# A change to a kernel

A Trainium2 kernel in Tile. Each change is traced through the code before it is run; then its result is given, and at the end why.

## The inputs

From the reference program:

~~~python
kernel_name = 'mk_cond_resid_d1_seqx_r2_f48a25'
_drawn_inputs = setup_inputs
def setup_inputs(seed: int=0):
    np.random.seed(seed)
    _w = jnp.asarray
    def _rec_inputs():
        import jax
        import jax.numpy as jnp
        _rk = jax.random.key(seed)
        x = -7.109e-05 + 0.9999 * jax.random.normal(jax.random.fold_in(_rk, 1), (128, 128, 512), jnp.float32)
        _lenS = 128 - jax.random.randint(jax.random.fold_in(_rk, 7), (128,), 0, max(1, 128 // 4) + 1, jnp.int32)
        _lenS2 = 128 - jax.random.randint(jax.random.fold_in(_rk, 8), (128,), 0, max(1, 128 // 4) + 1, jnp.int32)
        itok_B_0_8 = jax.random.randint(jax.random.fold_in(_rk, 11), (128,), 0, 9, jnp.int32)
        return (x, itok_B_0_8)
    x, itok_B_0_8 = _rec_inputs()
    def _L0_cond_setup():
        import jax, jax.numpy as jnp
        import numpy as np
        LN_EPS = 1e-05
        key = jax.random.key(seed)
        ks = jax.random.split(key, 8)
        B, S, H, A, L = (32, 1024, 512, 128, 10)
        return {'hidden_states': jax.random.normal(ks[0], (B, S, H), dtype=jnp.float32), 'language_ids': jax.random.randint(ks[1], (B,), 0, L, dtype=jnp.int64), 'W1': jax.random.normal(ks[2], (L, H, A), dtype=jnp.float32) * (1.0 / np.sqrt(H)), 'b1': jnp.zeros((L, A), dtype=jnp.float32), 'W2': jax.random.normal(ks[3], (L, A, H), dtype=jnp.float32) * (1.0 / np.sqrt(A)), 'b2': jnp.zeros((L, H), dtype=jnp.float32), 'gamma': jnp.ones((L, H), dtype=jnp.float32), 'beta': jnp.zeros((L, H), dtype=jnp.float32)}
    _L0_cond_all = _L0_cond_setup()
    _L0_cond_in = {k: v for k, v in _L0_cond_all.items() if k in ('W1', 'b1', 'W2', 'b2', 'gamma', 'beta')}
    del _L0_cond_all
    return {'x': x, 'itok_B_0_8': itok_B_0_8, 'L0_cond_W1': _L0_cond_in['W1'], 'L0_cond_b1': _L0_cond_in['b1'], 'L0_cond_W2': _L0_cond_in['W2'], 'L0_cond_b2': _L0_cond_in['b2'], 'L0_cond_gamma': _L0_cond_in['gamma'], 'L0_cond_beta': _L0_cond_in['beta']}
def setup_inputs(seed=0):
    import zlib
    import numpy as np
    out = dict(_drawn_inputs(seed))
    spreads = {'L0_cond_b1': (0.0, 0.1),
     'L0_cond_b2': (0.0, 0.1),
     'L0_cond_gamma': (1.0, 0.2),
     'L0_cond_beta': (0.0, 0.1)}
    factors = {}
    for name, (base, spread) in spreads.items():
        noise = np.random.default_rng([zlib.crc32(name.encode()), seed]).standard_normal(out[name].shape)
        drawn = base * np.exp(spread * noise) if base else spread * noise
        out[name] = jnp.asarray(drawn.astype(out[name].dtype))
    for name, factor in factors.items():
        out[name] = (out[name] * factor).astype(out[name].dtype)
    return out
~~~

## The kernel

This version passes the check below.

~~~python
from contextlib import ExitStack
import concourse.bass as bass
import concourse.tile as tile
from concourse import mybir
from concourse.masks import make_identity
from concourse._compat import with_exitstack
FP = mybir.dt.float32
BF = mybir.dt.bfloat16
I32 = mybir.dt.int32
AF = mybir.ActivationFunctionType
ALU = mybir.AluOpType
ET = mybir.EngineType
PSUM = bass.MemoryType.PSUM
P = 128
G = 4
EPS = 1e-5
BY_ID = 40
RING = 7
U = 2
@with_exitstack
def cond_resid_kernel(ctx: ExitStack, tc: tile.TileContext, x, itok, W1, b1, W2, b2, gamma, beta, out):
    nc = tc.nc
    B, S, H = x.shape
    L, _, A = W1.shape
    KC = H // P
    NG = B // G
    assert S == P and A == P and B % G == 0 and H % P == 0
    behind = mybir.DependencyInfo(mybir.DependencyClass.NoSync, mybir.DependencyReason.DATA)
    last = {}
    def keep(ins):
        engine = ins.ins.engine
        if engine in last:
            tc.add_manual_dep(ins.ins, last[engine], behind, reason="kept order")
        last[engine] = ins.ins.name
        return ins
    const = ctx.enter_context(tc.tile_pool(name="const", bufs=1))
    xp = ctx.enter_context(tc.tile_pool(name="xp", bufs=4))
    rp = ctx.enter_context(tc.tile_pool(name="rp", bufs=4))
    op = ctx.enter_context(tc.tile_pool(name="op", bufs=5))
    tp = ctx.enter_context(tc.tile_pool(name="tp", bufs=2))
    wp = ctx.enter_context(tc.tile_pool(name="wp", bufs=RING))
    st = ctx.enter_context(tc.tile_pool(name="st", bufs=6))
    p_x = ctx.enter_context(tc.tile_pool(name="p_x", bufs=1, space=PSUM))
    p_h = ctx.enter_context(tc.tile_pool(name="p_h", bufs=1, space=PSUM))
    p_s = ctx.enter_context(tc.tile_pool(name="p_s", bufs=1, space=PSUM))
    p_y = ctx.enter_context(tc.tile_pool(name="p_y", bufs=5, space=PSUM))
    xs = {}
    E = B - 5
    def load_x(g):
        t = xp.tile([P, G, H], FP, tag="x", name=f"x_{g}")
        keep(nc.sync.dma_start(out=t, in_=x[g * G : (g + 1) * G].rearrange("b s h -> s b h")))
        xs[g] = t
    def xb(b):
        return xs[b // G][:, b % G, :]
    rows = rp.tile([P, H], FP, tag="r", name="rows")
    b1r = const.tile([L, A], FP, name="b1r")
    w1 = const.tile([P, L, KC, A], FP, name="w1")
    w2 = const.tile([P, L * H], FP, name="w2")
    beta_b = const.tile([P, L * H], FP, name="beta_b")
    gamma_b = const.tile([P, L * H], FP, name="gamma_b")
    b2_b = const.tile([P, L * H], FP, name="b2_b")
    for g in range(3):
        xs[g] = xp.tile([P, G, H], FP, tag="x", name=f"x_{g}")
    def load_part(lo, hi):
        dst = xs[lo // G][:, lo % G : lo % G + hi - lo, :]
        keep(nc.sync.dma_start(out=dst, in_=x[lo:hi].rearrange("b s h -> s b h")))
    lang = const.tile([L, B + 1], I32, name="lang")
    keep(nc.sync.dma_start(out=lang[:, 0:B], in_=itok.rearrange("(o b) -> o b", o=1).to_broadcast([L, B])))
    keep(nc.scalar.dma_start(out=rows[0:L, :], in_=gamma))
    load_part(0, 1)
    keep(nc.scalar.dma_start(out=rows[L : 2 * L, :], in_=b2))
    load_part(1, 2)
    keep(nc.scalar.dma_start(out=b2_b[0:1, :], in_=b2.rearrange("(o l) h -> o (l h)", o=1)))
    load_part(2, 4)
    beta_rows = rp.tile([P, H], FP, tag="r", name="beta_rows")
    nc.gpsimd.memset(beta_rows, 0.0)
    for q in range(4):
        keep(nc.sync.dma_start(out=beta_rows[32 * q : 32 * q + L, :], in_=beta))
    keep(nc.scalar.dma_start(out=b1r, in_=b1))
    warm = const.tile([P, 1], FP, name="warm")
    keep(nc.vector.memset(warm, 1.0))
    keep(nc.scalar.activation(warm, warm, AF.Abs_reciprocal_sqrt))
    def load_w1(k):
        keep(
            nc.sync.dma_start(out=w1[:, :, k, :], in_=W1[:, k * P : (k + 1) * P, :].rearrange("l p a -> p l a"))
        )
    ones = const.tile([P, P], BF, name="ones")
    nc.gpsimd.memset(ones, 1.0)
    ident = const.tile([P, P], FP, name="ident")
    make_identity(nc, ident)
    weight = const.tile([L, B + 1], I32, name="weight")
    nc.gpsimd.iota(weight, [[-16, B + 1]], base=16 * B, channel_multiplier=-1)
    nc.gpsimd.iota(lang[:, B : B + 1], [[0, 1]], base=0, channel_multiplier=1)
    count = const.tile([L, L + 1], FP, name="count")
    nc.gpsimd.iota(count[:, 0:L], [[1, L]], base=0, channel_multiplier=0, allow_small_or_imprecise_dtypes=True)
    nc.gpsimd.iota(count[:, L : L + 1], [[0, 1]], base=0, channel_multiplier=1, allow_small_or_imprecise_dtypes=True)
    own = count[:, L : L + 1]
    eps = const.tile([P, 1], FP, name="eps")
    nc.gpsimd.memset(eps, EPS)
    R = 2 * L
    parts = const.tile([P, H], BF, name="parts")
    keep(nc.vector.memset(parts.bitcast(mybir.dt.uint32), 0))
    pick = const.tile([96, R], BF, name="pick")
    both = st.tile([P, R], FP, tag="both", name="both", bufs=1)[:96, :]
    keep(nc.vector.tensor_tensor(both, ident[:96, 0:R], ident[:96, 32 : 32 + R], ALU.add))
    keep(nc.vector.tensor_tensor(pick, both, ident[:96, 64 : 64 + R], ALU.add))
    keep(nc.vector.tensor_scalar(pick[:, 0:L], pick[:, 0:L], -0.5, None, ALU.mult))
    lids, w1s = {}, {}
    wrap = st.tile([L, B], I32, tag="wrap", name="wrap", bufs=1)
    keep(nc.vector.tensor_scalar(wrap, lang[:, 0:B], 0, L, ALU.is_lt, ALU.mult))
    keep(nc.vector.tensor_tensor(lang[:, 0:B], lang[:, 0:B], wrap, ALU.add))
    keep(nc.vector.tensor_scalar(lang[:, 0:B], lang[:, 0:B], 0, L - 1, ALU.max, ALU.min))
    seen = st.tile([L, B + 1], FP, tag="seen", name="seen", bufs=1)
    first = st.tile([L, 1], FP, tag="first", name="first", bufs=1)
    rank = st.tile([L, 1], FP, tag="rank", name="rank", bufs=1)
    above = st.tile([L, L], FP, tag="above", name="above", bufs=1)
    place = st.tile([L, L], FP, tag="place", name="place", bufs=1)
    own_of = st.tile([L, B], FP, tag="own", name="own_of", bufs=1)
    slots = const.tile([1, L + B], I32, name="slots")
    keep(nc.vector.scalar_tensor_tensor(seen, lang, own, weight, ALU.is_equal, ALU.mult))
    keep(nc.vector.tensor_reduce(first, seen, mybir.AxisListType.X, ALU.max))
    left = rp.tile([P, H], FP, tag="r", name="left")
    def rank_languages():
        order = p_s.tile([P, H], FP, tag="s", name="order")
        keep(nc.tensor.matmul(order[:L, 0:L], lhsT=first.to_broadcast([L, L]), rhs=ident[:L, :L], start=True, stop=True))
        keep(nc.vector.tensor_copy(parts[0:R, :], rows[0:R, :]))
        keep(nc.vector.tensor_scalar(above, order[:L, 0:L], first, None, ALU.is_gt, ALU.add, accum_out=rank))
        keep(nc.vector.tensor_scalar(own_of, lang[:, 0:B], own, None, ALU.is_equal))
        keep(nc.vector.tensor_scalar(place, count[:, 0:L], rank, None, ALU.is_equal))
        keep(nc.tensor.matmul(order[:1, L : 2 * L], lhsT=own, rhs=place, start=True, stop=True))
        keep(nc.tensor.matmul(order[:1, 2 * L : 2 * L + B], lhsT=rank, rhs=own_of, start=True, stop=True))
        keep(nc.vector.tensor_tensor(left[32 : 32 + R, :], rows[0:R, :], parts[0:R, :], ALU.subtract))
        keep(nc.vector.tensor_copy(slots, order[:1, L : 2 * L + B]))
    def rest_of_parts():
        keep(nc.vector.tensor_copy(parts[32 : 32 + R, :], left[32 : 32 + R, :]))
        keep(nc.vector.tensor_tensor(left[64 : 64 + R, :], left[32 : 32 + R, :], parts[32 : 32 + R, :], ALU.subtract))
        keep(nc.vector.tensor_copy(parts[64 : 64 + R, :], left[64 : 64 + R, :]))
    def values(src, engine, top):
        loads, vals = nc.values_load_multi_w_load_instructions(
            src,
            engines=[engine],
            min_val=0,
            max_val=top,
            skip_runtime_bounds_check_because="clamped, or counted, on the chip to 0..L-1 above",
        )
        for ins in loads:
            keep(ins)
        return vals
    def lid(b, engine):
        g = b // G
        if (g, engine) not in lids:
            lids[g, engine] = values(lang[0:1, g * G : (g + 1) * G], engine, L - 1)
        return lids[g, engine][b % G]
    def slot(b):
        if b < L:
            if ("slot", b) not in lids:
                lids["slot", b] = values(slots[0:1, L + b : L + b + 1], ET.PE, b)
            v = lids["slot", b]
            return v[0] if isinstance(v, (tuple, list)) else v
        g = b // G
        if ("slots", g) not in lids:
            lids["slots", g] = values(slots[0:1, L + g * G : L + (g + 1) * G], ET.PE, L - 1)
        return lids["slots", g][b % G]
    def load_by_id(b):
        w1s[b] = wp.tile([P, KC, A], FP, tag="w1s", name=f"w1s_{b}")
        src = W1[bass.ds(lid(b, ET.SP), 1)].rearrange("o (p k) a -> p (o k a)", k=KC)
        keep(nc.sync.dma_start(out=w1s[b].rearrange("p k a -> p (k a)"), in_=src))
    perm = []
    def load_slot(j):
        if j == 0:
            v = lid(0, ET.SP)
        else:
            if not perm:
                perm.extend(values(slots[0:1, 1:L], ET.SP, L - 1))
            v = perm[j - 1]
        src = W2[bass.ds(v, 1)].rearrange("o a h -> a (o h)")
        keep(nc.sync.dma_start(out=w2[:, j * H : (j + 1) * H], in_=src))
    load_by_id(0)
    load_slot(0)
    load_by_id(1)
    load_by_id(2)
    b1T = const.tile([P, L], FP, name="b1T")
    def transpose_b1():
        b1p = p_h.tile([P, P], FP, tag="h", name="b1p")
        keep(nc.tensor.transpose(b1p[:, :L], b1r, ident[:L, :L]))
        keep(nc.vector.tensor_copy(b1T, b1p[:, :L]))
    def spread_gamma(r):
        row = p_y.tile([P, H], FP, tag="y", name=f"row_{r}")
        pick_r = pick[:, r : r + 1].to_broadcast([96, P])
        keep(nc.tensor.matmul(row, lhsT=pick_r, rhs=parts[:96, :], start=True, stop=True))
        keep(nc.scalar.copy(gamma_b[:, r * H : (r + 1) * H], row))
    def spread_beta(lo, hi):
        for r in range(lo, hi):
            keep(nc.vector.stream_shuffle(beta_b[:, r * H : (r + 1) * H], beta_rows, [r] * 32))
    def spread_b2(lo, hi):
        cols = slice(lo * H, hi * H)
        keep(nc.gpsimd.partition_broadcast(b2_b[:, cols], b2_b[0:1, cols]))
    xT, hT, rs, os, ys, ssqs, nmeans, rstds = {}, {}, {}, {}, {}, {}, {}, {}
    phs, pxs, sums = {}, {}, {}
    def b2_by_matmul(b):
        return b < 4 or b == B - 1
    def b2_by_vector(b):
        return 8 <= b < B - 8 and (b % 4 == 1 if b < 24 else b % 16 in (1, 6, 11) or b % 32 == 30)
    def stage_w1(b):
        w1s[b] = wp.tile([P, KC, A], FP, tag="w1s", name=f"w1s_{b}")
        src = w1.rearrange("p l k a -> p (l k a)")[:, bass.ds(lid(b, ET.Activation) * (KC * A), KC * A)]
        keep(nc.scalar.copy(w1s[b].rearrange("p k a -> p (k a)"), src))
    def transpose_x(b):
        pxs[b] = p_x.tile([P, KC, P], FP, tag="xT", name=f"pxT_{b}")
        for k in range(KC):
            if b < BY_ID:
                cols = xb(b).rearrange("s (p k) -> s k p", k=KC)[:, k, :]
            else:
                cols = xb(b)[:, k * P : (k + 1) * P]
            keep(nc.tensor.transpose(pxs[b][:, k, :], cols, ident))
    def copy_xT(b):
        xT[b] = tp.tile([P, KC, P], FP, tag="xT", name=f"xT_{b}")
        keep(nc.scalar.copy(xT[b], pxs.pop(b)))
    def add_b2(b):
        if not b2_by_matmul(b) and not b2_by_vector(b):
            rs[b] = rp.tile([P, H], FP, tag="r", name=f"r_{b}")
            v = lid(b, ET.Pool)
            keep(nc.gpsimd.tensor_tensor(rs[b], xb(b), b2_b[:, bass.ds(v * H, H)], ALU.add))
    def add_beta(b):
        g, j = divmod(b, 2)
        if j == 0:
            os[g] = op.tile([P, 2, H], FP, tag="o", name=f"o_{g}")
        v = lid(b, ET.Pool)
        keep(nc.gpsimd.tensor_tensor(os[g][:, j, :], xb(b), beta_b[:, bass.ds(v * H, H)], ALU.add))
    def down(b):
        phs[b] = p_h.tile([P, P], FP, tag="h", name=f"ph_{b}")
        for k in range(KC):
            keep(
                nc.tensor.matmul(
                    phs[b], lhsT=w1s[b][:, k, :], rhs=xT[b][:, k, :], start=(k == 0), stop=(k == KC - 1)
                )
            )
        del xT[b], w1s[b]
    def relu(b):
        hT[b] = tp.tile([P, P], FP, tag="hT", name=f"hT_{b}", bufs=6)
        keep(nc.scalar.activation(hT[b], phs.pop(b), AF.Relu, bias=b1T[:, bass.ds(lid(b, ET.Activation), 1)]))
    def up(b):
        v = slot(b)
        ys[b] = p_y.tile([P, H], FP, tag="y", name=f"py_{b}")
        m = b2_by_matmul(b)
        if m:
            pick_b = pick[:, bass.ds(lid(b, ET.PE) + L, 1)].to_broadcast([96, P])
            keep(nc.tensor.matmul(ys[b], lhsT=pick_b, rhs=parts[:96, :], start=True, stop=False))
        keep(nc.tensor.matmul(ys[b], lhsT=hT[b], rhs=w2[:, bass.ds(v * H, H)], start=not m, stop=True))
        del hT[b]
    def col(tiles, b):
        return tiles[b // 2][:, b % 2 : b % 2 + 1]
    def vector_b2(b):
        if b2_by_vector(b):
            v = lid(b, ET.DVE)
            keep(nc.vector.tensor_tensor(ys[b], ys[b], b2_b[:, bass.ds(v * H, H)], ALU.add))
    def residual(b):
        r = rs.pop(b) if b in rs else xb(b)
        if b % 2 == 0:
            sums[b // 2] = st.tile([P, 2], FP, tag="sum", name=f"sum_{b // 2}")
        keep(
            nc.vector.scalar_tensor_tensor(ys[b], ys[b], 1.0, r, ALU.mult, ALU.add, accum_out=col(sums, b))
        )
    def negative_means(g):
        nmeans[g] = st.tile([P, 2], FP, tag="nmean", name=f"nmean_{g}")
        keep(
            nc.vector.scalar_tensor_tensor(
                nmeans[g], sums[g], -1.0 / H, ys[2 * g][:, 0:2], ALU.mult, ALU.bypass
            )
        )
    def scalar_means(g):
        nmeans[g] = st.tile([P, 2], FP, tag="nmean", name=f"nmean_{g}")
        keep(nc.scalar.activation(nmeans[g], sums[g], AF.Copy, scale=-1.0 / H))
    def square(b):
        g, j = divmod(b, 2)
        if j == 0:
            ssqs[g] = st.tile([P, 2], FP, tag="ssq", name=f"ssq_{g}")
        sq = tp.tile([P, H], FP, tag="sq", name=f"sq_{b}")
        keep(
            nc.scalar.activation(
                sq, ys[b], AF.Square, bias=col(sums, b), scale=-float(H), accum_out=col(ssqs, b)
            )
        )
    H3 = float(H) ** 3
    def root(ssq, t):
        keep(nc.scalar.activation(t, ssq, AF.Abs_reciprocal_sqrt, bias=eps, scale=1.0 / H3))
    def newton(n, ssq, t, u):
        if n == 1:
            keep(nc.vector.scalar_tensor_tensor(u, ssq, EPS * H3, t, ALU.add, ALU.mult))
        else:
            keep(nc.vector.scalar_tensor_tensor(u, u, 1.0 / H3, t, ALU.mult, ALU.mult))
    def newton_3(rstd, t, u):
        keep(nc.vector.scalar_tensor_tensor(rstd, u, -3.0, t, ALU.add, ALU.mult))
    parts_of = {}
    def of_pair(g):
        if g not in parts_of:
            parts_of[g] = p_s.tile([P, 2], FP, tag="s", name=f"root_{g}"), st.tile([P, 2], FP, tag="part", name=f"part_{g}")
        return parts_of[g]
    def deviation(g):
        root(ssqs[g], of_pair(g)[0])
    def rstd(g, n):
        t, u = of_pair(g)
        if n < 3:
            newton(n, ssqs[g], t, u)
        else:
            rstds[g] = st.tile([P, 2], FP, tag="rstd", name=f"rstd_{g}")
            newton_3(rstds[g], t, u)
            del ssqs[g], parts_of[g]
    def scale(b):
        v = lid(b, ET.DVE)
        keep(
            nc.vector.scalar_tensor_tensor(
                ys[b], ys[b], col(nmeans, b), gamma_b[:, bass.ds(v * H, H)], ALU.add, ALU.mult
            )
        )
    def finish(b):
        g, j = divmod(b, 2)
        o = os[g][:, j, :]
        keep(
            nc.vector.scalar_tensor_tensor(o, ys.pop(b), rstds[g][:, j : j + 1], o, ALU.mult, ALU.add)
        )
    def store(g):
        keep(nc.sync.dma_start(out=out[2 * g : 2 * g + 2].rearrange("b s h -> s b h"), in_=os.pop(g)))
        del rstds[g]
    def on(b):
        return 0 <= b < B
    shifts = {}
    def of_one(b):
        if -b not in parts_of:
            pool, tag = {E + 3: (p_h, "h"), E + 4: (p_x, "xT")}.get(b, (p_s, "s"))
            parts_of[-b] = pool.tile([P, 1], FP, tag=tag, name=f"root_of_{b}"), st.tile([P, 1], FP, tag="part", name=f"part_of_{b}")
        return parts_of[-b]
    def rstd_of(b, n):
        t, u = of_one(b)
        if n < 3:
            newton(n, ssqs[b], t, u)
        else:
            rstds[b] = st.tile([P, 1], FP, tag="rstd", name=f"rstd_{b}")
            newton_3(rstds[b], t, u)
    def deviation_of(b):
        ssqs[b] = st.tile([P, 1], FP, tag="ssq", name=f"ssq_{b}")
        sq = tp.tile([P, H], FP, tag="sq", name=f"sq_{b}")
        keep(nc.scalar.activation(sq, ys[b], AF.Square, bias=col(sums, b), scale=-float(H), accum_out=ssqs[b]))
        root(ssqs[b], of_one(b)[0])
    def rstd_col(b):
        return rstds[b] if b > E else rstds[b // 2][:, b % 2 : b % 2 + 1]
    def shift(b):
        shifts[b] = st.tile([P, 1], FP, tag="shift", name=f"shift_{b}")
        keep(nc.vector.tensor_scalar(shifts[b], col(nmeans, b), rstd_col(b), None, ALU.mult))
    def by_pool(b, scaled, cols=slice(0, H)):
        n = rp.tile([P, H], FP, tag="r", name=f"n_{b}")[:, cols]
        bias = 0.0 if scaled else shifts[b]
        keep(nc.scalar.activation(n, ys[b][:, cols], AF.Identity, bias=bias, scale=rstd_col(b)))
        if not scaled:
            keep(nc.gpsimd.tensor_tensor(n, n, gamma_b[:, bass.ds(lid(b, ET.Pool) * H, H)], ALU.mult))
        o = os[b // 2][:, b % 2, cols]
        keep(nc.gpsimd.tensor_tensor(o, n, o, ALU.add))
    def store_last(b, engine=nc.sync, cols=slice(0, H)):
        keep(engine.dma_start(out=out[b][:, cols], in_=os[b // 2][:, b % 2, cols]))
    def finish_cols(b, cols=slice(0, H)):
        o = os[b // 2][:, b % 2, cols]
        keep(nc.vector.scalar_tensor_tensor(o, ys[b][:, cols], rstd_col(b), o, ALU.mult, ALU.add))
    def tail(b):
        p = E // 2
        residual(b)
        if b == E + 1:
            rstd(p, 1)
            scale(E - 1)
            rstd(p, 2)
            finish(E - 2)
            store(p - 1)
            rstd(p, 3)
            deviation_of(b)
            shift(E)
            by_pool(E, False)
        elif b == E + 2:
            rstd_of(b - 1, 1)
            negative_means(b // 2)
            rstd_of(b - 1, 2)
            finish_cols(E - 1)
            store_last(E - 1)
            rstd_of(b - 1, 3)
            store_last(E)
            deviation_of(b)
        elif b == E + 3:
            left, right = slice(0, H // 2), slice(H // 2, H)
            few, most = slice(0, H // 4), slice(H // 4, H)
            shift(b - 2)
            by_pool(b - 2, False)
            residual(b + 1)
            rstd_of(b - 1, 1)
            scale(b - 1)
            negative_means(b // 2)
            rstd_of(b - 1, 2)
            deviation_of(b)
            scale(b)
            rstd_of(b - 1, 3)
            rstd_of(b, 1)
            deviation_of(b + 1)
            rstd_of(b, 2)
            finish_cols(b - 1, most)
            by_pool(b - 1, True, few)
            store_last(b - 2, nc.scalar)
            store_last(b - 1, nc.scalar)
            rstd_of(b, 3)
            rstd_of(b + 1, 1)
            finish_cols(b)
            store_last(b)
            rstd_of(b + 1, 2)
            scale(b + 1)
            rstd_of(b + 1, 3)
            for cols in (left, right):
                finish_cols(b + 1, cols)
                store_last(b + 1, nc.sync, cols)
    def spin(n, width):
        idle = p_s.tile([P, H], FP, tag="s", name="idle")
        for _ in range(n):
            keep(
                nc.tensor.matmul(
                    idle[:, :width], lhsT=ones, rhs=ones[:, 0:1].to_broadcast([P, width]), start=True, stop=True
                )
            )
    spin(7, H)
    rank_languages()
    def x_turn(b):
        transpose_x(b)
        copy_xT(b)
    def ahead(n):
        if n == 3:
            load_slot(1)
            load_part(4, 6)
        elif n == 5:
            load_part(6, 8)
        elif n == 7:
            load_part(8, 10)
        elif n == 9:
            load_part(10, 12)
        load_by_id(n)
        if 3 < n < L + 2:
            load_slot(n - 2)
    x_turn(0)
    transpose_b1()
    rest_of_parts()
    x_turn(1)
    spread_b2(0, L // 2)
    spread_b2(L // 2, L)
    spread_gamma(0)
    spread_gamma(1)
    spread_beta(0, 2)
    spread_beta(2, 4)
    down(0)
    relu(0)
    spread_gamma(2)
    spread_gamma(3)
    spread_beta(4, 6)
    x_turn(2)
    for n in range(3, RING + 1):
        ahead(n)
    up(0)
    down(1)
    relu(1)
    spread_gamma(4)
    spread_gamma(5)
    spread_beta(6, 8)
    spread_beta(8, 10)
    for i in range(3, B + U):
        b = i - U - 1
        if b > G and b % G == 2 and b // G + 3 < NG:
            load_x(b // G + 3)
        if i == 6:
            load_x(3)
        if i in (16, 21, 26, 31):
            load_w1((i - 16) // 5)
        if on(i):
            transpose_x(i)
        if b <= E:
            add_b2(b + 2)
            add_beta(b)
        if on(i - 1):
            down(i - 1)
        if i + RING - 2 < BY_ID:
            ahead(i + RING - 2)
        if i < 5:
            for r in (2 * i, 2 * i + 1):
                spread_gamma(r)
        if on(i):
            copy_xT(i)
        if b == 2:
            scalar_means(0)
            deviation(0)
        if on(i - 1):
            relu(i - 1)
        if BY_ID <= i + 1 and on(i + 1):
            stage_w1(i + 1)
        if on(i - U):
            up(i - U)
        g, half = divmod(b, 2)
        p = g - 1
        mine, old = 0 <= p < B // 2, 0 <= p - 1 < B // 2
        if b == E:
            add_b2(b + 3)
            add_beta(b + 1)
            add_b2(b + 4)
            for n in range(b + 2, B):
                add_beta(n)
        if b > E:
            tail(b)
        elif half == 0:
            if on(b):
                vector_b2(b)
                residual(b)
                square(b)
            if mine:
                scale(2 * p)
                rstd(p, 1)
            if old:
                finish(2 * p - 1)
                store(p - 1)
        else:
            if on(b):
                vector_b2(b)
            if mine:
                rstd(p, 2)
            if on(b):
                residual(b)
                square(b)
            if mine:
                rstd(p, 3)
                scale(2 * p + 1)
            if mine:
                finish(2 * p)
        if 0 < g and b <= E and half == 1:
            scalar_means(g)
            deviation(g)
        for n, engine in ((i + 3, ET.Activation), (b + 1, ET.DVE), (b + 5, ET.Pool)):
            if on(n):
                lid(n, engine)
        if on(i - U + 3):
            slot(i - U + 3)
_INS = [
    "x",
    "itok_B_0_8",
    "L0_cond_W1",
    "L0_cond_b1",
    "L0_cond_W2",
    "L0_cond_b2",
    "L0_cond_gamma",
    "L0_cond_beta",
]
_OUTS = [((128, 128, 512), "float32")]
def kernel(**inputs):
    import numpy as _np
    import concourse.bacc as _bacc
    import concourse.tile as _tile
    from concourse import mybir as _mybir
    from concourse.bass_utils import run_bass_kernel_spmd as _run
    nc = _bacc.Bacc("TRN2", target_bir_lowering=False, num_devices=1)
    arrays, args = {}, []
    for name in _INS:
        a = _np.ascontiguousarray(inputs[name])
        arrays[f"in_{name}_dram"] = a
        args.append(nc.dram_tensor(f"in_{name}_dram", a.shape, _mybir.dt.from_np(a.dtype), kind="ExternalInput").ap())
    for i, (shape, dtype) in enumerate(_OUTS):
        dt = _mybir.dt.from_np(_np.dtype(dtype))
        args.append(nc.dram_tensor(f"out_{i}_dram", shape, dt, kind="ExternalOutput").ap())
    with _tile.TileContext(nc) as tc:
        cond_resid_kernel(tc, *args)
    r = _run(nc, [arrays], core_ids=[0])
    got = tuple(r.results[0][f"out_{i}_dram"] for i in range(len(_OUTS)))
    return got[0]
~~~

## The check

Each version is built for the chip and then run in the instruction-level simulator with its race detector on. The run must end, and the outputs must be finite and agree with the reference within bounds. A version can fail by a data race, a semaphore race, a deadlock, NaN or inf, wrong values, a read of memory that it has not written, or a refusal by the build. The simulator fills memory that was never written with NaN and refuses most reads of bytes that still belong to an earlier tile. Tile gives a tile its slot at its first write; tiles of one tag take their slots in the order in which the code first writes them, while other ready work may be reordered; a deadlock over slots is found when the kernel is built. The race detector takes semaphore waits and drains, with what follows from them, as order. Queue order serves between TensorE's matmuls and transposes, except in the row-tile case below; on another engine it does not order a compute instruction's write after an earlier compute instruction's read, whatever the distance. It also counts as data races, when nothing orders them, two engines on one PSUM bank and 32-partition quadrant, reads included; two matmuls from different row tiles of one tiling mode into one bank and quadrant; and two Pool instructions in which different Q7 cores both read or both write the same 16 partitions, the cores being counted from each operand's start partition. A wait on an engine's compute instruction covers its earlier compute instructions. Most reads of SBUF or PSUM bytes last written under another tensor's name are refused, padding included.

## Change 1, to the kernel above

~~~diff
--- before.py
+++ after.py
@@ -66,16 +66,13 @@
         keep(nc.sync.dma_start(out=dst, in_=x[lo:hi].rearrange("b s h -> s b h")))
     lang = const.tile([L, B + 1], I32, name="lang")
     keep(nc.sync.dma_start(out=lang[:, 0:B], in_=itok.rearrange("(o b) -> o b", o=1).to_broadcast([L, B])))
-    keep(nc.scalar.dma_start(out=rows[0:L, :], in_=gamma))
+    keep(nc.scalar.dma_start(out=rows[0:L, :], in_=beta))
     load_part(0, 1)
-    keep(nc.scalar.dma_start(out=rows[L : 2 * L, :], in_=b2))
+    keep(nc.scalar.dma_start(out=rows[L : 2 * L, :], in_=gamma))
     load_part(1, 2)
+    keep(nc.scalar.dma_start(out=rows[2 * L : 3 * L, :], in_=b2))
+    load_part(2, 4)
     keep(nc.scalar.dma_start(out=b2_b[0:1, :], in_=b2.rearrange("(o l) h -> o (l h)", o=1)))
-    load_part(2, 4)
-    beta_rows = rp.tile([P, H], FP, tag="r", name="beta_rows")
-    nc.gpsimd.memset(beta_rows, 0.0)
-    for q in range(4):
-        keep(nc.sync.dma_start(out=beta_rows[32 * q : 32 * q + L, :], in_=beta))
     keep(nc.scalar.dma_start(out=b1r, in_=b1))
     warm = const.tile([P, 1], FP, name="warm")
     keep(nc.vector.memset(warm, 1.0))
@@ -97,14 +94,14 @@
     own = count[:, L : L + 1]
     eps = const.tile([P, 1], FP, name="eps")
     nc.gpsimd.memset(eps, EPS)
-    R = 2 * L
+    R = 3 * L
     parts = const.tile([P, H], BF, name="parts")
     keep(nc.vector.memset(parts.bitcast(mybir.dt.uint32), 0))
     pick = const.tile([96, R], BF, name="pick")
     both = st.tile([P, R], FP, tag="both", name="both", bufs=1)[:96, :]
     keep(nc.vector.tensor_tensor(both, ident[:96, 0:R], ident[:96, 32 : 32 + R], ALU.add))
     keep(nc.vector.tensor_tensor(pick, both, ident[:96, 64 : 64 + R], ALU.add))
-    keep(nc.vector.tensor_scalar(pick[:, 0:L], pick[:, 0:L], -0.5, None, ALU.mult))
+    keep(nc.vector.tensor_scalar(pick[:, L : 2 * L], pick[:, L : 2 * L], -0.5, None, ALU.mult))
     lids, w1s = {}, {}
     wrap = st.tile([L, B], I32, tag="wrap", name="wrap", bufs=1)
     keep(nc.vector.tensor_scalar(wrap, lang[:, 0:B], 0, L, ALU.is_lt, ALU.mult))
@@ -119,22 +116,23 @@
     slots = const.tile([1, L + B], I32, name="slots")
     keep(nc.vector.scalar_tensor_tensor(seen, lang, own, weight, ALU.is_equal, ALU.mult))
     keep(nc.vector.tensor_reduce(first, seen, mybir.AxisListType.X, ALU.max))
-    left = rp.tile([P, H], FP, tag="r", name="left")
+    def upper(t, lo):
+        return t[lo : lo + R, :].bitcast(BF)[:, 1 : 2 * H : 2]
     def rank_languages():
         order = p_s.tile([P, H], FP, tag="s", name="order")
         keep(nc.tensor.matmul(order[:L, 0:L], lhsT=first.to_broadcast([L, L]), rhs=ident[:L, :L], start=True, stop=True))
-        keep(nc.vector.tensor_copy(parts[0:R, :], rows[0:R, :]))
+        keep(nc.vector.tensor_tensor(rows[32 : 32 + R, :], rows[0:R, :], upper(rows, 0), ALU.subtract))
         keep(nc.vector.tensor_scalar(above, order[:L, 0:L], first, None, ALU.is_gt, ALU.add, accum_out=rank))
         keep(nc.vector.tensor_scalar(own_of, lang[:, 0:B], own, None, ALU.is_equal))
         keep(nc.vector.tensor_scalar(place, count[:, 0:L], rank, None, ALU.is_equal))
+        keep(nc.vector.tensor_tensor(parts[64 : 64 + R, :], rows[32 : 32 + R, :], upper(rows, 32), ALU.subtract))
+        keep(nc.scalar.copy(parts[0:R, :], upper(rows, 0)))
+        keep(nc.scalar.copy(parts[32 : 32 + R, :], upper(rows, 32)))
+        return order
+    def place_languages(order):
         keep(nc.tensor.matmul(order[:1, L : 2 * L], lhsT=own, rhs=place, start=True, stop=True))
         keep(nc.tensor.matmul(order[:1, 2 * L : 2 * L + B], lhsT=rank, rhs=own_of, start=True, stop=True))
-        keep(nc.vector.tensor_tensor(left[32 : 32 + R, :], rows[0:R, :], parts[0:R, :], ALU.subtract))
         keep(nc.vector.tensor_copy(slots, order[:1, L : 2 * L + B]))
-    def rest_of_parts():
-        keep(nc.vector.tensor_copy(parts[32 : 32 + R, :], left[32 : 32 + R, :]))
-        keep(nc.vector.tensor_tensor(left[64 : 64 + R, :], left[32 : 32 + R, :], parts[32 : 32 + R, :], ALU.subtract))
-        keep(nc.vector.tensor_copy(parts[64 : 64 + R, :], left[64 : 64 + R, :]))
     def values(src, engine, top):
         loads, vals = nc.values_load_multi_w_load_instructions(
             src,
@@ -184,14 +182,20 @@
         b1p = p_h.tile([P, P], FP, tag="h", name="b1p")
         keep(nc.tensor.transpose(b1p[:, :L], b1r, ident[:L, :L]))
         keep(nc.vector.tensor_copy(b1T, b1p[:, :L]))
-    def spread_gamma(r):
+    def spread(r, copier):
+        t = (beta_b, gamma_b)[r // L]
         row = p_y.tile([P, H], FP, tag="y", name=f"row_{r}")
         pick_r = pick[:, r : r + 1].to_broadcast([96, P])
         keep(nc.tensor.matmul(row, lhsT=pick_r, rhs=parts[:96, :], start=True, stop=True))
-        keep(nc.scalar.copy(gamma_b[:, r * H : (r + 1) * H], row))
-    def spread_beta(lo, hi):
-        for r in range(lo, hi):
-            keep(nc.vector.stream_shuffle(beta_b[:, r * H : (r + 1) * H], beta_rows, [r] * 32))
+        dst = t[:, r % L * H : (r % L + 1) * H]
+        if copier is nc.scalar:
+            keep(nc.scalar.copy(dst, row))
+        else:
+            keep(nc.vector.tensor_copy(dst, row))
+    turn = [r // 2 + (L if r % 2 == 0 else 0) for r in range(2 * L)]
+    def spread_turn(lo, hi):
+        for n in range(lo, hi):
+            spread(turn[n], nc.scalar if n % 2 else nc.vector)
     def spread_b2(lo, hi):
         cols = slice(lo * H, hi * H)
         keep(nc.gpsimd.partition_broadcast(b2_b[:, cols], b2_b[0:1, cols]))
@@ -244,7 +248,7 @@
         ys[b] = p_y.tile([P, H], FP, tag="y", name=f"py_{b}")
         m = b2_by_matmul(b)
         if m:
-            pick_b = pick[:, bass.ds(lid(b, ET.PE) + L, 1)].to_broadcast([96, P])
+            pick_b = pick[:, bass.ds(lid(b, ET.PE) + 2 * L, 1)].to_broadcast([96, P])
             keep(nc.tensor.matmul(ys[b], lhsT=pick_b, rhs=parts[:96, :], start=True, stop=False))
         keep(nc.tensor.matmul(ys[b], lhsT=hT[b], rhs=w2[:, bass.ds(v * H, H)], start=not m, stop=True))
         del hT[b]
@@ -420,8 +424,8 @@
                     idle[:, :width], lhsT=ones, rhs=ones[:, 0:1].to_broadcast([P, width]), start=True, stop=True
                 )
             )
-    spin(7, H)
-    rank_languages()
+    spin(6, H)
+    order = rank_languages()
     def x_turn(b):
         transpose_x(b)
         copy_xT(b)
@@ -438,31 +442,23 @@
         load_by_id(n)
         if 3 < n < L + 2:
             load_slot(n - 2)
+    spread_b2(0, L // 2)
+    spread_b2(L // 2, L)
     x_turn(0)
     transpose_b1()
-    rest_of_parts()
+    place_languages(order)
     x_turn(1)
-    spread_b2(0, L // 2)
-    spread_b2(L // 2, L)
-    spread_gamma(0)
-    spread_gamma(1)
-    spread_beta(0, 2)
-    spread_beta(2, 4)
+    spread_turn(0, 4)
     down(0)
     relu(0)
-    spread_gamma(2)
-    spread_gamma(3)
-    spread_beta(4, 6)
+    spread_turn(4, 8)
     x_turn(2)
     for n in range(3, RING + 1):
         ahead(n)
-    up(0)
     down(1)
     relu(1)
-    spread_gamma(4)
-    spread_gamma(5)
-    spread_beta(6, 8)
-    spread_beta(8, 10)
+    spread_turn(8, 11)
+    up(0)
     for i in range(3, B + U):
         b = i - U - 1
         if b > G and b % G == 2 and b // G + 3 < NG:
@@ -480,9 +476,8 @@
             down(i - 1)
         if i + RING - 2 < BY_ID:
             ahead(i + RING - 2)
-        if i < 5:
-            for r in (2 * i, 2 * i + 1):
-                spread_gamma(r)
+        if i < 6:
+            spread_turn(3 * i + 2, 3 * i + 5)
         if on(i):
             copy_xT(i)
         if b == 2:
~~~

### Trace

1. The hunks in order.
 - Row loads: `beta`, `gamma`, `b2` go to `rows[0:10]`, `rows[10:20]`, `rows[20:30]`; `beta_rows`, its memset and four DMAs go.
 - `R` becomes 30; the widths of `pick` and `both` follow, and the -0.5 factor moves to columns 10..19.
 - `left` and `rest_of_parts` go. `upper` views the odd bf16 halves of `rows`. ScalarE now writes `parts[0:30]` and `parts[32:62]`, and VectorE writes `parts[64:94]`. `place_languages(order)` is split off.
 - `spread(r, copier)` fills `beta_b` or `gamma_b` through tag "y"; `turn` and `spread_turn` order the rows.
 - `up` picks b2 at `+ 2 * L`.
 - `spin(6, H)`; `spread_b2` moves ahead of `x_turn(0)`; `up(0)` moves after `spread_turn(8, 11)`.
 - In the loop, `if i < 6` spreads turns `3 * i + 2` to `3 * i + 4`.

2. Are the new operands legal? `t[lo : lo + R, :].bitcast(BF)[:, 1 : 2 * H : 2]` gives indices 1, 3, ..., 1023: 512 elements, matching H. The start is 2 bytes into a row, which element alignment for bf16 allows. `rows[0:R]` and `upper(rows, 0)` both start in quadrant 0; `rows[32:62]` and `upper(rows, 32)` both start in quadrant 1. The Trainium skill, "VectorE: DVE Perf Modes", ties its hang to two SBUF inputs starting in different quadrants, so neither instruction qualifies.

3. Is every byte of `rows` written before it is read? The three DMAs cover partitions 0..29. VectorE writes 32..61 by `rows[32 : 32 + R, :]` before `upper(rows, 32)` is read. Partitions 30, 31 and 62 upward are read nowhere. These are all under one name, `rows`, and Tile tracks the DMA, VectorE and ScalarE dependencies.

4. Is the three-way split right? The upper half of an fp32 is its truncation to 8 significant bits. The first subtraction leaves at most 16 bits, the second at most 8, which bf16 holds. The `parts` memset leaves partitions 30, 31, 62, 63, 94 and 95 zero. `pick` sums ident columns 0..29, 32..61 and 64..93, all inside 128, so column r picks partitions r, 32+r and 64+r. Gamma r=10..19 carries -0.5, matching `newton_3`, whose result is -2 times the reciprocal root. Beta r=0..9 and b2 r=20..29 are unscaled, and `up` uses `lid + 2 * L`. The values close.

5. Does `order` keep its slot? `idle` is first in tag "s", then `order`; the next tile of that tag is `root_0` at b=2, traced after `place_languages`. PE order is ranking matmul, `x_turn(0)`, b1 transpose, placement matmuls, and VectorE has `rank`, `place` and `own_of` queued before its b1T copy. No cycle. The first reader of `slots` is `load_slot(1)` in `ahead(3)` or the `slot` call of `up(0)`, both after the `slots` copy.

6. Can tag "y" run out? It has five slots. Before `up(0)` only rows circulate, each freed by its copy. At i=3 py_0 is live and rows 11..13 pass, then py_1. At i=4 rows 14..16 pass, then py_2. At i=5 three ys are live, rows 17..19 use the two others, then py_3. At i=6 no row is left and `up(4)` takes the fifth; `finish(0)` is in the same trip. The kept PE order waits only on copies earlier in the VectorE and ScalarE sequences. No deadlock.

7. The "xT" and "h" tags: xT_2 needs `down(0)`, already queued; xT_3 needs `down(1)`, queued before the loop. `ph_1` needs `relu(0)`, earlier. `rp` loses two early tiles, so its pressure falls. These close.

8. Does the set of turns cover everything? `turn[n]` is 10 + n/2 for even n and (n-1)/2 for odd n. Calls cover 0..3, 4..7, 8..10, 11..13 (i=3), 14..16 (i=4), 17..19 (i=5). Each of 20 rows is spread once.

9. Are gamma rows written before a read? `scale(0)` needs p=0 with half 0, so g=1, b=2, i=5. It stands after `spread_turn(17, 20)` in that trip, so all ten gamma rows precede it. Closed.

10. Are beta rows written before a read? The read is `beta_b[:, bass.ds(v * H, H)]` in `add_beta(b)`, called under `if b <= E`. With U=2, b = i - 3, so i=3 calls `add_beta(0)`. That call stands above `if i < 6: spread_turn(...)`. Turns 0..10 are done by then, and the odd ones 1, 3, 5, 7, 9 write beta rows 0..4. Rows 5..9 are unwritten when the read is traced. The version before had finished `spread_beta(8, 10)` ahead of the loop.

11. The next trips. i=4, `add_beta(1)`: turns through 13, beta rows 0..6. i=5, `add_beta(2)`: turns through 16, beta rows 0..7. i=6, `add_beta(3)`: all ten rows. The dangerous reads are those of batches 0, 1 and 2.

12. Does scheduling rescue them? The spreads traced after a read become writes behind it: Tile makes the ScalarE copy wait for the Pool read (WAR), never the reverse. So a late row is unwritten on every schedule. No other write touches `beta_b`, which is a const tile with bufs=1.

13. Which rows are read? `itok_B_0_8` is drawn from 0..8. The read is bad if batch 0 has an id of 5 or more, batch 1 of 7 or more, or batch 2 of 8. The drawn numbers are not in the text. With uniform ids the three reads are clean with 5/9 * 7/9 * 8/9, about 0.38. Rows 5 to 9 hold NaN until written, so a bad id is a read of never-written bytes.

14. The Pool neighbours: `spread_b2` writes `b2_b` in two disjoint column ranges, and its source row comes from the DMA into `b2_b[0:1]` traced earlier. The move changes no operand. `add_b2(2)` and `add_b2(3)` do nothing because of `b2_by_matmul`, and the first real one, batch 4, is later. Closed.

15. Weighing: arithmetic, slots, quadrants and PSUM sharing close. What remains is `add_beta(0..2)` traced ahead of the beta rows 5 to 9. It depends on three drawn ids and not on the schedule, and fails more often than not. The forecast is a read of `beta_b` columns never written; a pass would rest on small ids in the first three batches.

Verdict before the run: it reads memory that it has not written, or goes out of bounds (chance of passing: 41 in 100).

### Result

The version read memory that it had not written, or went out of bounds.

~~~text
RuntimeError: Attempt to read data for sbuf tensor beta_b_92 (id: 10) accessed memory that's uninitialized
~~~

## Trying a fix

Step 10 found this. The message's `beta_b_92` is the tile `beta_b`; it names neither row nor batch, so the read is likely `add_beta(0)`, `add_beta(1)` or `add_beta(2)`. The line at fault is `turn`: all ten beta rows must fall within its first 11 turns.

~~~diff
--- before.py
+++ after.py
@@ -193,5 +193,5 @@
         else:
             keep(nc.vector.tensor_copy(dst, row))
-    turn = [r // 2 + (L if r % 2 == 0 else 0) for r in range(2 * L)]
+    turn = list(range(2 * L))
     def spread_turn(lo, hi):
         for n in range(lo, hi):
~~~

Turns 0 to 9 now fill beta rows 0 to 9 before the loop, ahead of `add_beta(0)`. Turns 10 to 19 fill gamma, ending at i=5 above `scale(0)`. The number of spreads, their places, the alternating copiers and the use of tag "y" stay the same, so no new slot risk arises. What remains is a second fault hidden by the first, in the strided bf16 views or the moved placement matmuls; both look sound. Chance of passing: 88 in 100.

The patched version passed the check.

The run confirms that each row which its ids select is filled before its read; the order of the calls shows the same for all ten rows. The patched version was not run on a chip. It cures the fault and adds no wait beyond the data's own. It gives up the interleaving: one gamma row, not six, is spread before the loop. "must fall within its first 11 turns" holds only while the `spread_turn` calls stay put; spreading more turns before the loop would also serve.

## Why change 1 failed

Tile can order a read only behind writes traced before it; a spread traced later becomes a write that waits for the read. The check refuses most reads of unwritten memory, this one included. Before the change, all the `spread_beta` calls, the last of them `spread_beta(8, 10)`, stood ahead of the loop and so ahead of every `add_beta`.

A chip would be harmed (not run): `add_beta` would add whatever bytes lay in that column block, and `finish` carries them into the output.

The trace in hindsight. The forecast was right. Steps 10 to 12 decided it and hold: the read is traced above the missing rows, the danger ends with batch 2, and no schedule rescues it. Step 13 rested on ids that are not printed; the result settles that at least one reached an unwritten row, though not which. Its product recounts to about 0.38. The patched version's pass bears out the closing of slots, operands and the three-way split in steps 2 to 7. Step 9's conclusion, gamma complete at `spread_turn(17, 20)` before `scale(0)`, also holds for the patched version, where the last gamma row falls on the last turn.

To carry over. When a change spreads table filling over loop trips, list for each trip which rows are written above the first dynamic read, and test that against the whole id range, for each table separately.
